# A change to a kernel

A Trainium2 kernel in raw Bass. Each change is traced through the code before it is run; then its result is given, and at the end why.

## The inputs

From the reference program:

~~~python
kernel_name = 'mk_gnn_ffn_d1_gnn_r8_3ebd99'
~~~

The reference program's inputs, by name, type and shape:

~~~text
x: float32 [6250, 256]
src: int32 [206250]
dst: int32 [206250]
edge_weight: float32 [206250]
L0_gnn_W6: float32 [256, 256]
L0_gnn_b6: float32 [256]
L0_gnn_W7: float32 [256, 256]
L0_gnn_b7: float32 [256]
L0_gnn_Wp: float32 [256, 256]
L0_gnn_bp: float32 [256]
L0_ffn_gamma: float32 [256]
L0_ffn_beta: float32 [256]
L0_ffn_Wr: float32 [256, 8]
L0_ffn_br: float32 [8]
L0_ffn_W1: float32 [8, 256, 512]
L0_ffn_b1: float32 [8, 512]
L0_ffn_W2: float32 [8, 512, 256]
L0_ffn_b2: float32 [8, 256]
~~~

## The kernel

This version passes the check below. Parts that the changes do not touch are left out, as marked.

~~~python
from contextlib import ExitStack
import concourse.bass as bass
from concourse import mybir
F32 = mybir.dt.float32
BF16 = mybir.dt.bfloat16
I32 = mybir.dt.int32
U32 = mybir.dt.uint32
ALU = mybir.AluOpType
ACT = mybir.ActivationFunctionType
AX_X = mybir.AxisListType.X
RMAX = bass.bass_isa.ReduceOp.max
P = 128
# ... lines 13 to 17 left out
GROWS = 64
# ... lines 19 to 21 left out
X_LOADS = 5
STATS_FROM = 3
PT = 2
# ... lines 25 to 27 left out
CHUNKS = 24
CT = 30
DT = CHUNKS * CT
TW = 7
LOOP_GROUPS = 96
STEP_FROM = 3
GROUP_AT = [7 * s + 2 for s in range(GPI)]
# ... lines 35 to 46 stand in the diff
def ceil_div(a, b):
    return -(-a // b)
class Links:
    def __init__(self, eng, sem):
        self.eng, self.sem, self.base, self.n = eng, sem, 0, 0
    def at(self, base):
        self.base, self.n = base, 0
        return self
    def __call__(self, ins, wait=None):
# ... lines 56 to 61 left out
def gnn_moe_kernel(nc, A):
    x, src, dst, ew = A["x"], A["src"], A["dst"], A["edge_weight"]
    out = A["out"]
    N, D = A["n_nodes"], x.shape[1]
    E8 = src.shape[1]
    NG = A["n_groups"]
    NE = A["n_experts"]
    H = A["hidden"]
    KD = D // P
    HC = H // P
    NIT = E8 // (TG * GPI)
    FULL, REM = NG // GPI, NG % GPI
    NPAIR = ceil_div(N, PT * P)
    NB = NPAIR * PT
    XB_ALL = ceil_div(N, P)
# ... lines 77 to 79 left out
    ROW = D + 1
    LAST = N - (NPAIR - 1) * PT * P
    AWID = P + TW
    KEYS = XB_ALL * TW
    MID = KEYS // 2
    G0 = DT // TG
    L1_GROUPS = NG - G0
    TAIL = L1_GROUPS - LOOP_GROUPS
    ZROWS = NB * P + P
# ... lines 89 to 92 left out
    XB = NB // X_LOADS
    with ExitStack() as ctx:
        def sb(name, shape, dt=F32):
            return ctx.enter_context(nc.sbuf_tensor(name, shape, dt))
        def sem(name):
            return ctx.enter_context(nc.semaphore(name))
        def sems(name, n):
            return [sem(f"{name}{i}") for i in range(n)]
        table = [nc.dram_tensor(f"table{i}", (XB_ALL * P, ROW), F32, kind="Internal").ap() for i in range(2)]
        zsum = [nc.dram_tensor(f"zsum{i}", (ZROWS, ROW), F32, kind="Internal").ap() for i in range(2)]
# ... lines 103 to 109 stand in the diff
        src_i = sb("src_i", [P, E8], I32)
# ... lines 111 to 121 left out
        off_i = sb("off_i", [P, DT], I32)
# ... lines 123 to 127 left out
        iota_b = sb("iota_b", [P, P], BF16)
        iota_key = sb("iota_key", [P, KEYS + 1], BF16)
        row_f = sb("row_f", [P, 1])
        ident = sb("ident", [P, P])
        zrow = sb("zrow", [P, 2, PT, ROW])
# ... lines 133 to 139 stand in the diff
        ones_b = sb("ones_b", [P, P], BF16)
        next_of = sb("next_of", [P, NE])
# ... lines 142 to 147 left out
        sd_col = sb("sd_col", [P, NB])
        rs_out = sb("rs_out", [P, NB])
# ... lines 150 to 156 left out
        GAT_W = RING * TG * ROW
# ... lines 158 to 162 left out
        XP_W = XB_ALL * ROW
# ... lines 164 to 166 left out
        arena = sb("arena", [P, GAT_W + OHK_W + PART_W + CM_W + OHL_W + OHG_W + XP_W + A_W + SC_W])
        o_ohk = GAT_W
# ... lines 169 to 173 left out
        o_a = o_xp + XP_W
        o_sc = o_a + A_W
        def area(first, words):
            return arena[:, first:first + words]
# ... lines 178 to 183 left out
        xp = area(o_xp, XP_W).rearrange("p (h n) -> p h n", h=XB_ALL)
# ... lines 185 to 213 left out
        dif = area(o_a + E8, 2 * E8)
# ... lines 215 to 220 stand in the diff
                n = 1
# ... lines 222 to 229 left out
                    return a.rearrange("p (a b c) -> p a b c", a=shape[0], b=shape[1])
# ... lines 231 to 237 stand in the diff
        b2s = l2(D)[0:NE, :]
# ... lines 239 to 252 left out
        wsel = l2(PT, 2, NE)
# ... lines 254 to 271 stand in the diff
        n_blk_i = moe(NE).bitcast(I32)
# ... lines 273 to 276 left out
        first_f = moe(P)
# ... lines 278 to 284 stand in the diff
        di_bc = slow(WIN)
# ... lines 286 to 291 left out
        bank = [ctx.enter_context(nc.psum_tensor(f"bank{i}", [P, 512], F32)) for i in range(8)]
        def split(ap, a):
            return ap.rearrange("p (a n) -> p a n", a=a)
# ... lines 295 to 297 left out
        ps_b = [bank[i][:, 0:KEYS] for i in (3, 4)]
# ... lines 299 to 305 stand in the diff
        ps_b2 = split(bank[3][:, :], PT)
        ps_lg = split(bank[7][:, 0:PT * NE], PT)
# ... lines 308 to 314 stand in the diff
        src_in, w_in, x_in, consts_in, late_in = (sem(n) for n in ("src_in", "w_in", "x_in", "consts_in", "late_in"))
        zero_made, l2_consts_in = sem("zero_made"), sem("l2_consts_in")
# ... lines 317 to 322 stand in the diff
        do_closed, clamp_made, root_made, xp_scaled = (
            sem(n) for n in ("do_closed", "clamp_made", "root_made", "xp_scaled"))
        stats_made, rows_summed, f_links = (sem(n) for n in ("stats_made", "rows_summed", "f_links"))
        f_norm, f_T, f_xT, f_mm, f_feat = (sem(n) for n in ("f_norm", "f_T", "f_xT", "f_mm", "f_feat"))
        table_in = sems("table_in", 2)
        onehot_made, parts_made, built, added = (sem(n) for n in ("onehot_made", "parts_made", "built", "added"))
        zeroed, chunk_stored = sem("zeroed"), sem("chunk_stored")
# ... lines 330 to 334 left out
        zs_ready, z_mm, zc_ready = sem("zs_ready"), sem("z_mm"), sem("zc_ready")
        z_stored = sems("z_stored", 2)
        z_in = [sems(f"z_in{L}_", 2) for L in range(2)]
        din_made, din_root, din_links = sem("din_made"), sem("din_root"), sem("din_links")
        zr_made, T_mm, h_ready = sems("zr_made", 2), sems("T_mm", 2), sems("h_ready", 2)
        p_mm, p_out, p_stored = sem("p_mm"), sem("p_out"), sem("p_stored")
        xb_in, proj_mm, ln_links, x1_ready, u_ready, z_ready, zT_mm, zT_ready = (
            sem(n) for n in ("xb_in", "proj_mm", "ln_links", "x1_ready", "u_ready", "z_ready", "zT_mm", "zT_ready"))
        lg_mm, router_links, delta_ready, tanh_ready, wf_ready, wT_mm, wT_ready = (
# ... lines 344 to 353 stand in the diff
            sem(n) for n in ("xe_T", "xe_ready", "h_mm", "gelu_done", "y_mm", "y_ready"))
        out_stored = sem("out_stored")
        slow_first, slow_links, pass_moved = sem("slow_first"), sem("slow_links"), sem("pass_moved")
        win_s, win_mm, win_done, di_made = (sem(n) for n in ("win_s", "win_mm", "win_done", "di_made"))
        e_in, e_t, e_root, e_s, e_mm, pass_mm, pass_out, pass_stored = (
            sem(n) for n in ("e_in", "e_t", "e_root", "e_s", "e_mm", "pass_mm", "pass_out", "pass_stored"))
        do_in_table, idx_in = sem("do_in_table"), sem("idx_in")
        e_gathered, rows_stored = sem("e_gathered"), sem("rows_stored")
# ... lines 362 to 365 left out
        LOADED = 10
# ... lines 367 to 375 left out
        def pair_rows(t, b):
            return t[bass.ds(b * (PT * P), PT * P), :].rearrange("(t p) n -> p t n", p=P)
        PAIRS_FROM = STATS_FROM + X_LOADS
        ONES = 2 * (FULL - PAIRS_FROM) - NPAIR
        NORM_SLOT, XT_SLOT, PRODUCT_SLOT, FEAT_SLOT = (0, 3), (3, 6), (2, 5), (5, 7)
        assert 0 <= ONES
        def degree_iterations(eng, f, between=None):
# ... lines 383 to 390 left out
            def twos(it):
                first = it * 2 - (2 * PAIRS_FROM + ONES)
# ... lines 393 to 396 left out
        def wait_apart(eng, sem_, value):
            if not isinstance(value, int):
                eng.compute_val(value)
            eng.wait_ge(iota_made, 3)
            eng.wait_ge(sem_, value)
# ... lines 402 to 441 left out
        def pair_starts():
            slot, starts = 0, []
            for b in sorted(range(NPAIR), key=lambda b: (pair_from(b), b)):
                slot = max(slot, pair_from(b))
# ... lines 446 to 448 left out
        STARTS = pair_starts()
        SLOTS = STARTS[-1][0] + PAIR_SLOTS
        STAGES_AT = [[(i, b, n - slot) for i, (slot, b) in enumerate(STARTS) if 0 <= n - slot < PAIR_SLOTS]
# ... lines 452 to 460 stand in the diff
                exp_i[0:1, first:last], [eng.engine], min_val=0, max_val=NE - 1,
                skip_runtime_bounds_check_because="exp_i is clamped to 0..7 where it is made")
            return dict(zip(range(first, last), of))
        def experts_at(eng, j, first, last, of):
            if j == first or j == WHOLE or (j - first) % LOADED == 0:
                return experts_from(eng, max(j - 1, 0), min(j + LOADED, last, WHOLE if j < WHOLE else BLOCKS))
# ... lines 467 to 474 stand in the diff
                f(n, c if c < CHUNKS else None, j, n if n < L1_GROUPS else None, STAGES_AT[n])
# ... lines 476 to 478 left out
        def _(sp):
            sp.dma_start(src_i[:, :], src).then_inc(src_in, 16)
            sp.dma_start(w_sb[:, :], ew).then_inc(w_in, 16)
            for i in range(X_LOADS):
                rows = x[i * XB * P:(i + 1) * XB * P, :].rearrange("(t p) n -> p t n", p=P)
                sp.wait_ge(dve_setup, 1)
                sp.dma_start(x_all[:, i * XB:(i + 1) * XB], rows).then_inc(x_in, 16)
# ... lines 486 to 489 left out
            zero_rows = zrow[:, 0, 0, :]
            def zero_fill(L, first):
                sp.dma_start(zsum[L][first, :], zero_rows).then_inc(z_stored[L], 16)
            sp.wait_ge(zero_made, 1)
            for L in range(2):
                for i in range(TAIL_FILLS):
                    zero_fill(L, slice(ZROWS - (i + 1) * P, ZROWS - i * P))
            end, bulk = E8 - 1, P - 16
            again = ([(dst_l, dst)],
                     [(prev_l[1:bulk + 1, :], dst[0:bulk, :]), (prev_l[bulk + 1:P, :], dst[bulk:P - 1, :]),
                      (prev_l[0:1, 1:], dst[P - 1:P, 0:end])],
# ... lines 501 to 506 left out
            for i, loads in enumerate(again):
                sp.wait_ge(f_norm, ceil_div((i + 1) * E8, PT * D))
                for t, a in loads:
                    sp.dma_start(t, a).then_inc(late_in, 16)
            for i in range(TABLE0_PARTS):
                first, last = i * XB, min((i + 1) * XB, XB_ALL)
# ... lines 513 to 515 left out
            def store_group(L, n):
                m = L * L1_GROUPS + n
                base = sp.value_load(bg_i[0:1, G0 + n:G0 + n + 1], min_val=0, max_val=ZROWS - GROWS)
# ... lines 519 to 523 left out
            def store_rows(L, c):
                base = chunk_base(c)
# ... lines 526 to 547 left out
            def store_table(b):
                sp.wait_ge(p_out, b + 1)
                if isinstance(b, int) and b == NPAIR - 1:
                    sp.dma_start(table[1][b * PT * P:, :], xp[:, XB_ALL - 1]).then_inc(p_stored, 16)
                else:
                    sp.dma_start(pair_rows(table[1], b), xp[:, bass.ds(b * PT, PT)]).then_inc(p_stored, 16)
# ... lines 554 to 558 left out
                    sp.dma_start(t, a).then_inc(l2_consts_in, 16)
# ... lines 560 to 578 stand in the diff
                for L in range(2):
# ... lines 580 to 615 left out
                def layer2_slot(n, c, j, g, stages):
                    for i, b, s in stages:
# ... lines 618 to 621 left out
                        else:
                            sp.wait_ge(z_stored[1], 16 * (ZERO_FILLS[1] + min(n, L1_GROUPS)))
                            if b in MERGED_PAIRS:
                                sp.wait_ge(zd_stored[1], 16 * CHUNKS)
# ... lines 626 to 632 left out
                        store_group(1, g)
# ... lines 634 to 646 stand in the diff
                for L in range(2):
# ... lines 648 to 675 left out
                load_l2_consts()
# ... lines 677 to 698 stand in the diff
            sp.dma_start(out[0:whole, :].rearrange("(a r) n -> a (r n)", a=PARTS_OUT),
                         acc[0:whole, :].rearrange("(a r) n -> a (r n)", a=PARTS_OUT)).then_inc(out_stored, 16)
            sp.dma_start(out[whole:N, :], acc[whole:N, :]).then_inc(out_stored, 16)
            sp.wait_ge(out_stored, 32)
        @block.gpsimd
        def _(pool):
# ... lines 705 to 710 stand in the diff
            def gathers(L, n):
# ... lines 712 to 715 left out
                for j in range(TG):
                    col = (G0 + n) * TG + j
# ... lines 718 to 729 stand in the diff
                pool.wait_ge(y_ready, j + 1)
                if j and (j >= WHOLE or j % 2 == 0):
# ... lines 732 to 738 stand in the diff
                pool.wait_ge(src_in, 16)
                pool.wait_ge(table_in[0], 16 * TABLE0_PARTS)
                for n in range(L1_GROUPS):
                    gathers(0, n)
# ... lines 743 to 758 stand in the diff
                    pool.wait_ge(src_in, 16)
                    def one(g):
                        wait_apart(pool, idx_in, (g + L * GALL) * 16 + 16)
                        for j in range(TG):
                            pool.indirect_dma_start(gat[:, 0, j, :], None, table[L],
                                                    bass.IndirectOffsetOnAxis(ap=idx[:, j:j + 1], axis=0)
# ... lines 765 to 777 stand in the diff
            dve.memset(zrow[:, 0, 0, :], 0.0).then_inc(zero_made, 1)
            dve.memset(zc[:], 0.0)
# ... lines 780 to 797 stand in the diff
            step(dve.tensor_single_scalar(src_hi_i, src_i[:, :], 7, op=ALU.logical_shift_right))
# ... lines 799 to 810 left out
            def rsqrt_of(link, var):
                v, y, a, b = (rv[:, i, 0:var.shape[-1]] for i in range(4))
                half = rvi[:, 0:var.shape[-1]]
# ... lines 814 to 888 left out
# ... lines 889 to 900 stand in the diff
# ... lines 901 to 1030 left out
            def residual_and_norms(i, slot, sent_pairs):
# ... lines 1032 to 1039 left out
                normalize(xs, x1, norm_of(ln, x1)).then_inc(u_ready, 1)
# ... lines 1041 to 1047 stand in the diff
            def by_choice(ap):
                return ap.rearrange("p t k e -> p (t k) e")
            def router(i, b, slot):
# ... lines 1051 to 1067 left out
                route(dve.tensor_scalar(wtop[:, :, 0], dlt[:, 1, :], 0.5, 0.5, ALU.mult, ALU.add))
# ... lines 1069 to 1075 stand in the diff
                link = Links(dve, mask_links)
                first = float((NPAIR - 1) * PT * P)
                link(dve.tensor_scalar(valid, tok[:, NB - PT:NB], float(N), None, ALU.is_lt))
                link(dve.tensor_scalar(trash, tok[:, NB - PT:NB], TRASH - first, None, ALU.add))
                link(dve.scalar_tensor_tensor(out=idx_f[:, :, 0], in0=trash, scalar=-1.0, in1=valid, op0=ALU.mult,
                                              op1=ALU.mult))
# ... lines 1082 to 1088 stand in the diff
                dve.wait_ge(wT_mm, i + 1)
                place(dve.tensor_tensor(pos, ps_rank[:, 0:PT], bc_mid(next_of[:, :], PT), ALU.add), wait_apart)
                dve.tensor_tensor(next_of[:, :], next_of[:, :], ps_rank[:, PT], ALU.add)
                place(dve.tensor_tensor(chosen, chosen, pos.unsqueeze(2).broadcast_to([P, PT, 2, NE]), ALU.mult))
# ... lines 1093 to 1099 stand in the diff
            def pair_stage(i, b, s, slot, turn, sent_pairs):
                if s == 0:
                    scale_pair(1, b, i, slot, turn, i, False)
                if s == 1:
                    residual_and_norms(i, slot, sent_pairs)
                if s == 2:
                    router(i, b, slot)
# ... lines 1107 to 1112 stand in the diff
                if n == 4 * CHUNKS:
# ... lines 1114 to 1118 left out
                for i, b, s in stages:
# ... lines 1120 to 1133 stand in the diff
                link(dve.tensor_copy(n_blk_i, n_blk))
# ... lines 1135 to 1148 left out
                link(dve.scalar_tensor_tensor(out=first_f[:, 0:n], in0=at, scalar=float(P), in1=first_f[:, 0:n],
# ... lines 1150 to 1156 stand in the diff
                    link(dve.tensor_scalar(taken, taken, float(n), 0.0, ALU.add, ALU.max))
# ... lines 1158 to 1165 left out
            def block_weights(j, e):
                if j >= W1_RING:
                    dve.wait_ge(h_mm, j - W1_RING + 1)
                dve.tensor_copy(w1_e[:, j % W1_RING].rearrange("p k h -> p (k h)"),
                                w1_sb[:, bass.ds(e, 1)].rearrange("p a n -> p (a n)")).then_inc(w1_made, 1)
            def weights_ready():
                dve.wait_ge(w1_in, 16 * NE)
            def experts(first, last):
                of = None
                for j in range(first, last):
                    of = experts_at(dve, j, first, last, of)
                    block_weights(j, of[j])
            def weights_at(n):
                js = blocks_at(n)
                experts(js[0] + (2 if js[0] else 0), js[-1] + 3)
            def slow_layer(L):
                first, link, E_STEPS = Links(dve, slow_first), Links(dve, slow_links), 8
# ... lines 1183 to 1260 left out
            with dve.Else():
# ... lines 1262 to 1268 left out
                slow_layer(0)
# ... lines 1270 to 1286 stand in the diff
                r, n = s % RING, it * GPI + s
# ... lines 1288 to 1458 left out
            for s in range(REM):
# ... lines 1460 to 1465 stand in the diff
                for c in range(2):
# ... lines 1467 to 1532 left out
        def _(pe):
# ... lines 1534 to 1594 left out
                last.then_inc(z_mm, 1)
# ... lines 1596 to 1601 stand in the diff
                                            ident[:, :])
# ... lines 1603 to 1645 left out
            def second_bias(i):
                pe.wait_ge(wT_ready, i + 1)
                pe.wait_ge(x1_ready, i + 1)
# ... lines 1649 to 1654 stand in the diff
                if s == 2:
# ... lines 1656 to 1661 stand in the diff
                if s == 2:
                    logits(i)
                if s == 3:
                    second_bias(i)
            def layer2_slot(n, c, j, g, stages):
# ... lines 1667 to 1681 left out
                for i, _, s in stages[:1]:
                    stage_last(i, s)
# ... lines 1684 to 1689 stand in the diff
                if n == L1_GROUPS:
                    pe.wait_ge(zs_ready, 2 * L1_GROUPS)
                    pe.wait_ge(zc_ready, 2 * L1_GROUPS)
                    pe.wait_ge(zcd_ready[1], CHUNKS)
# ... lines 1694 to 1699 left out
                for i, _, s in stages[-1:]:
                    stage_first(i, i % 2, s)
# ... lines 1702 to 1707 stand in the diff
                    pe.wait_ge(xe_ready, j)
# ... lines 1709 to 1754 left out
            with pe.If(bad < 1):
# ... lines 1756 to 1782 left out
                    tail_pair(b)
# ... lines 1784 to 1789 stand in the diff
                for L in range(2):
# ... lines 1791 to 1810 left out
                    if L == 0:
                        with pe.Fori(0, NPAIR) as b:
# ... lines 1813 to 1822 stand in the diff
                for j in range(FRONT):
                    of = experts_at(pe, j, 0, FRONT, of)
                    block_step(j, of)
            of = None
            for j in range(FRONT, BLOCKS):
                of = experts_at(pe, j, FRONT, BLOCKS, of)
                block_step(j, of)
            block_down(BLOCKS - 1, of[BLOCKS - 1])
def kernel(**inputs):
# ... lines 1832 to 1837 left out
    ne, _, h = a["L0_ffn_W1"].shape
# ... lines 1839 to 1847 left out
    xp = np.zeros((rows, d), a["x"].dtype)
# ... lines 1849 to 1866 left out
    aps.update(n_nodes=n, n_groups=n_groups, n_experts=ne, hidden=h)
# ... lines 1868 to 1870 left out
~~~

## The check

Each version is built for the chip and then run in the instruction-level simulator with its race detector on. The run must end, and the outputs must be finite and agree with the reference within bounds. A version can fail by a data race, a semaphore race, a deadlock, NaN or inf, wrong values, a read of memory that it has not written, or a refusal by the build. The simulator fills memory that was never written with NaN and refuses most reads of bytes that still belong to an earlier tile.

## Change 1, to the kernel above

~~~diff
--- before.py
+++ after.py
@@ -35,12 +35,11 @@
 COMBINE_AFTER = 3
 EARLY_PAIRS, LOOP_PAIRS, TAIL_FROM = 9, 22, 4
 MERGED_PAIRS = 10, 11
-PAIR_SLOTS, PAIR_EVERY = 4, 3
+PAIR_SLOTS, PAIR_EVERY = 6, 3
 CAP = 6400
-PAY = 265
-XB_RING, W1_RING = 5, 4
-BLOCKS, LATE_PAIRS, PER_SLOT, FILL_FROM = 105, 2, 2, 40
-SEND_LAG = 5
+PAY = 264
+XB_RING, W1_RING, AHEAD = 8, 4, 6
+BLOCKS, LATE_PAIRS, PER_SLOT = 105, 2, 2
 PARTS_OUT = 16
 TINY_EW = 2.0 ** -15
 HUGE_EW = 2.0 ** 40
@@ -103,7 +102,8 @@
         rows_of = nc.dram_tensor("rows_of", (GALL * P, TG * ROW), F32, kind="Internal").ap()
         chunks = nc.dram_tensor("chunks", (CHUNKS * P, XB_ALL * AWID), F32, kind="Internal").ap()
         FILL, TRASH = NE * CAP, NE * CAP + P
-        sorted_x = nc.dram_tensor("sorted_x", (TRASH + PT * P, PAY), F32, kind="Internal").ap()
+        PLACES, LAST_ROWS = NE * CAP // P, XB_ALL * P - P
+        rows_x = nc.dram_tensor("rows_x", (NB * P, PAY), F32, kind="Internal").ap()
         acc = nc.dram_tensor("acc", (NB * P, D), F32, kind="Internal").ap()
         w_sb = sb("w_sb", [P, E8])
         rel = sb("rel", [P, E8])
@@ -133,7 +133,8 @@
         zr_all = sb("zr_all", [P, 2 * PT * D])
         zr = zr_all[:, :].rearrange("p (a t n) -> p a t n", a=2, t=PT)
         hT = sb("hT", [P, KD, PT * P])
-        pay0 = sb("pay0", [P, PAY])
+        iota_col = sb("iota_col", [P, PLACES], BF16)
+        no_part = sb("no_part", [1, P], BF16)[:, :]
         tok_i = sb("tok_i", [P, NB], I32)
         tok = sb("tok", [P, NB])
         tri = sb("tri", [P, P], BF16)
@@ -215,6 +216,7 @@
         iota_i = area(o_a, P).bitcast(I32)
         row_i = area(o_a + P, 1).bitcast(I32)
         key_i = area(o_a + 2 * P, KEYS).bitcast(I32)
+        col_n = area(o_a + 2 * P + KEYS, PLACES).bitcast(I32)
         def taker(first, last):
             at = [first]
             def take(*shape):
@@ -231,7 +233,6 @@
                 return a
             return take
         zx = taker(o_ohk, o_cm)(2, PT, PAY)
-        zx_i = area(o_ohk, 2 * PT * PAY).bitcast(I32).rearrange("p (a t n) -> p a t n", a=2, t=PT)
         l2 = taker(o_sc, o_sc + SC_W)
         wp = l2(KD, D)
         wr = l2(KD, NE)
@@ -254,18 +255,27 @@
         either = l2(PT * NE // 2).bitcast(BF16).rearrange("p (t e) -> p t e", t=PT)
         pos = l2(PT, NE)
         idx_f = l2(PT, 2)
-        idx_i = l2(2, PT, 2).bitcast(I32)
+        idx_i = l2(PT, 2).bitcast(I32)
+        col_i = l2(PT, 2).bitcast(I32)
+        lo_i = l2(PT, 2).bitcast(I32)
+        col_f = l2(PT, 2)
+        lo_t = l2(PT, 2)
+        tile_part = l2(PT)
+        row_part = l2(PT, 2)
+        oh_col = off_i[:, 0:PLACES].bitcast(BF16).rearrange("p (k n) -> p k n", k=2)
+        oh_part = off_i[:, PLACES:PLACES + 2 * P].bitcast(BF16).rearrange("p (k i n) -> p k i n", k=2, i=2)
         valid = l2(PT)
         trash = l2(PT)
         moe = taker(o_xp, o_sc)
         w1_sb = moe(NE, KD * H)
         w2_sb = moe(NE, HC * D)
         o_w1e = o_xp + NE * (KD * H + HC * D)
-        o_xe = o_w1e + W1_RING * KD * H + 2 * HC * P
         w1_e = moe(W1_RING, KD, H)
         hs = moe(2, HC, P)
         xe = moe(XB_RING, PAY)
-        row_e = area(o_xe, XB_RING * PAY).bitcast(I32).rearrange("p (r n) -> p r n", r=XB_RING)[:, :, PAY - 1:PAY]
+        row_e = moe(BLOCKS).bitcast(I32)
+        listed = moe(PLACES + 1).bitcast(I32)
+        last_row = moe(1)
         xeT = moe(2, KD, P)
         ye = moe(2, D)
         n_blk = moe(NE)
@@ -278,7 +288,6 @@
         exp_f = moe(P)
         first_i = moe(P).bitcast(I32)
         exp_i = moe(P).bitcast(I32)
-        fill_i = moe(NE).bitcast(I32)
         slow = taker(o_a + 6 * E8, o_sc)
         wbase = slow(1)
         relw = slow(TG)
@@ -299,7 +308,7 @@
         ps_ap = bank[2][:, 0:ROW]
         ps_seg = bank[0][:, 0:ROW]
         ps_z = bank[1][0:GROWS, 0:ROW]
-        ps_T = split(bank[6][:, :], KD)
+        ps_T = split(bank[4][:, :], KD)
         ps_f = split(bank[7][:, :], PT)
         ps_proj = split(bank[3][:, :], PT)
         ps_zT = split(bank[4][:, :], KD)
@@ -308,7 +317,8 @@
         ps_wT = split(bank[7][0:NE, P:(1 + PT) * P], PT)
         ps_rank = split(bank[4][:, 0:(PT + 1) * NE], PT + 1)
         ps_xe = split(bank[0][:, 0:KD * P], KD)
-        ps_h = [split(bank[i][:, :], HC) for i in (2, 5)]
+        ps_h = [split(bank[i][:, :], HC) for i in (2, 6)]
+        ps_list = bank[5][:, 0:PLACES]
         ps_y = bank[1][:, 0:D]
         ps_win = bank[5][:, 0:WIN]
         ps_pass = bank[0][0:WIN, 0:ROW]
@@ -317,6 +327,7 @@
         iota_made, dve_setup, src_made = sem("iota_made"), sem("dve_setup"), sem("src_made")
         part_made, rest_made = sem("part_made"), sem("rest_made")
         bad_made, bad_shared, setup_done = sem("bad_made"), sem("bad_shared"), sem("setup_done")
+        scale_made = sem("scale_made")
         scalars_made, late_used = sem("scalars_made"), sem("late_used")
         hi_ready, oh_made = sem("hi_ready"), sem("oh_made")
         squares_ready, act_lo_ready, deg_free = sem("squares_ready"), sem("act_lo_ready"), sem("deg_free")
@@ -344,10 +355,11 @@
             sem(n) for n in ("lg_mm", "router_links", "delta_ready", "tanh_ready", "wf_ready", "wT_mm", "wT_ready"))
         b2_mm, acc_ready, acc_stored, place_links, placed, mask_links = (
             sem(n) for n in ("b2_mm", "acc_ready", "acc_stored", "place_links", "placed", "mask_links"))
-        sent = sem("sent")
+        x_stored, hot_ready, list_mm = sem("x_stored"), sem("hot_ready"), sem("list_mm")
+        list_closed, list_copied, last_row_made = sem("list_closed"), sem("list_copied"), sem("last_row_made")
         w1_in, w2_in = sem("w1_in"), sem("w2_in")
-        count_links, counted, pay0_made, filled = (
-            sem(n) for n in ("count_links", "counted", "pay0_made", "filled"))
+        count_links, counted, row_made = (
+            sem(n) for n in ("count_links", "counted", "row_made"))
         xe_in = sems("xe_in", XB_RING)
         w1_made, y_added = sem("w1_made"), sems("y_added", 2)
         xe_T, xe_ready, h_mm, gelu_done, y_mm, y_ready = (
@@ -452,9 +464,9 @@
                      for n in range(SLOTS)]
         WHOLE = 2 * ceil_div((NPAIR - LATE_PAIRS) * PT * P * 2 - NE * (2 * P - 1), 2 * P)
         FRONT = PER_SLOT * (SLOTS - L1_GROUPS)
-        LISTED_AT = STARTS[NPAIR - LATE_PAIRS - 1][0] + PAIR_SLOTS - 1
-        assert STARTS[-1][1] == NPAIR - 1 and LISTED_AT + 2 * SEND_LAG - PAIR_SLOTS - 2 < L1_GROUPS + 1
-        assert 4 * CHUNKS < LISTED_AT and FRONT + XB_RING < FILL_FROM and FILL_FROM + NE < WHOLE
+        LISTED_AT = STARTS[NPAIR - LATE_PAIRS - 1][0] + 3
+        COPIED_AT = LISTED_AT + 3
+        assert STARTS[-1][1] == NPAIR - 1 and 4 * CHUNKS < LISTED_AT and COPIED_AT < L1_GROUPS and WHOLE % 2 == 0
         def experts_from(eng, first, last):
             eng.wait_ge(counted, 1 if last <= WHOLE else 2)
             _, of = nc.values_load_multi_w_load_instructions(
@@ -467,8 +479,6 @@
             return of
         def blocks_at(n):
             return range(PER_SLOT * (n - L1_GROUPS), PER_SLOT * (n - L1_GROUPS + 1)) if n >= L1_GROUPS else range(0)
-        SENDS_AT = [[(i, n - slot - SEND_LAG) for i, (slot, b) in enumerate(STARTS) if n - slot - SEND_LAG in (0, 1)]
-                    for n in range(SLOTS + SEND_LAG)]
         def layer2_slots(f):
             for n in range(SLOTS):
                 c, j = n // 4, n % 4
@@ -560,19 +570,12 @@
             def load_x(i, b):
                 sp.wait_ge(x1_ready, i)
                 sp.dma_start(xin, pair_rows(x, b)).then_inc(xb_in, 16)
+            def store_x(i, b, slot):
+                sp.wait_ge(wf_ready, i + 1)
+                sp.dma_start(pair_rows(rows_x, b), zx[:, slot]).then_inc(x_stored, 16)
             def store_acc(i, b):
                 sp.wait_ge(acc_ready, i + 1)
                 sp.dma_start(pair_rows(acc, b), xs).then_inc(acc_stored, 16)
-            def load_block(j):
-                first = sp.value_load(first_i[0:1, j:j + 1], min_val=0, max_val=FILL)
-                if j >= XB_RING:
-                    sp.wait_ge(y_added[(j - XB_RING) % 2], 16 * ((j - XB_RING) // 2 + 1))
-                sp.dma_start(xe[:, j % XB_RING], sorted_x[bass.ds(first, P), :]).then_inc(xe_in[j % XB_RING], 16)
-            def first_blocks():
-                sp.wait_ge(counted, 1)
-                sp.wait_ge(sent, 16 * 2 * PT * (NPAIR - LATE_PAIRS))
-                for j in range(XB_RING):
-                    load_block(j)
             bad = flag(sp)
             with sp.If(bad < 1):
                 base = chunk_base(CHUNKS - 1)
@@ -634,13 +637,9 @@
                     if n == 4 * CHUNKS - 1:
                         merge_rows(1)
                         store_rows(1, CHUNKS - 1)
-                    if n == L1_GROUPS:
-                        first_blocks()
-                    for j in blocks_at(n):
-                        if j >= PER_SLOT:
-                            load_block(j - PER_SLOT + XB_RING)
                     for i, b, s in stages:
-                        if s == PAIR_SLOTS - 1:
+                        if s == 3:
+                            store_x(i, b, i % 2)
                             store_acc(i, b)
                 layer2_slots(layer2_slot)
             with sp.Else():
@@ -677,22 +676,8 @@
                 with sp.Fori(0, NPAIR) as b:
                     load_pair(1, b, 0, b, b)
                     load_x(b, b)
+                    store_x(b, b, 0)
                     store_acc(b, b)
-                first_blocks()
-                for j in range(PER_SLOT, FRONT):
-                    load_block(j - PER_SLOT + XB_RING)
-            for j in range(FRONT - PER_SLOT + XB_RING, BLOCKS):
-                if j == FILL_FROM:
-                    sp.wait_ge(sent, 16 * 2 * PT * NPAIR)
-                    sp.wait_ge(pay0_made, 1)
-                    sp.wait_ge(counted, 2)
-                    sp.dma_start(sorted_x[FILL:FILL + P, :], pay0[:, :]).then_inc(filled, 16)
-                if FILL_FROM <= j < FILL_FROM + NE:
-                    end = sp.value_load(fill_i[0:1, j - FILL_FROM:j - FILL_FROM + 1], min_val=0, max_val=FILL)
-                    sp.dma_start(sorted_x[bass.ds(end, P), :], pay0[:, :]).then_inc(filled, 16)
-                if j == WHOLE:
-                    sp.wait_ge(filled, 16 * (1 + NE))
-                load_block(j)
             for i in range(2):
                 sp.wait_ge(y_added[i], 16 * ((BLOCKS + 1 - i) // 2))
             whole = N // PARTS_OUT * PARTS_OUT
@@ -705,6 +690,7 @@
             pool.iota(iota_i, pattern=[[1, P]], base=0, channel_multiplier=0).then_inc(iota_made, 1)
             pool.iota(row_i, pattern=[[0, 1]], base=0, channel_multiplier=1).then_inc(iota_made, 1)
             pool.iota(tok_i[:, :], pattern=[[P, NB]], base=0, channel_multiplier=1).then_inc(iota_made, 1)
+            pool.iota(col_n, pattern=[[1, PLACES]], base=-(PLACES // 2), channel_multiplier=0).then_inc(iota_made, 1)
             pool.iota(key_i, pattern=[[1, KEYS]], base=-MID, channel_multiplier=0).then_inc(iota_made, 1)
             pool.wait_ge(bad_made, 1)
             pool.partition_all_reduce(bad_all[:, :], bad_f[:, 7:8], P, RMAX).then_inc(bad_shared, 1)
@@ -718,12 +704,15 @@
                     pool.indirect_dma_start(gat[:, r, j, :], None, table[L],
                                             bass.IndirectOffsetOnAxis(ap=src_i[:, col:col + 1], axis=0)
                                             ).then_inc(gathered[r], 16)
-            def send(i, slot, q):
-                wait_apart(pool, placed, i + 1)
-                if q == 0 or not isinstance(i, int) or i == NPAIR - 1:
-                    wait_apart(pool, sent, (i * (2 * PT) + q) * 16)
-                pool.indirect_dma_start(sorted_x, bass.IndirectOffsetOnAxis(
-                    ap=idx_i[:, slot, q // 2, q % 2:q % 2 + 1], axis=0), zx[:, slot, q // 2, :], None).then_inc(sent, 16)
+            def take_block(j):
+                if j in (0, WHOLE):
+                    pool.wait_ge(x_stored, 16 * (NPAIR if j else NPAIR - LATE_PAIRS))
+                pool.wait_ge(row_made, j + 1)
+                if j >= XB_RING:
+                    pool.wait_ge(y_ready, j - XB_RING + 1)
+                pool.indirect_dma_start(xe[:, j % XB_RING], None, rows_x,
+                                        bass.IndirectOffsetOnAxis(ap=row_e[:, j:j + 1], axis=0)
+                                        ).then_inc(xe_in[j % XB_RING], 16)
             def add_block(j):
                 if j in (0, WHOLE):
                     pool.wait_ge(acc_stored, 16 * (NPAIR if j else NPAIR - LATE_PAIRS))
@@ -732,7 +721,7 @@
                     for i in range(2):
                         if (j + 1 - i) // 2:
                             pool.wait_ge(y_added[i], 16 * ((j + 1 - i) // 2))
-                pool.indirect_dma_start(acc, bass.IndirectOffsetOnAxis(ap=row_e[:, j % XB_RING], axis=0),
+                pool.indirect_dma_start(acc, bass.IndirectOffsetOnAxis(ap=row_e[:, j:j + 1], axis=0),
                                         ye[:, j % 2], None, compute_op=ALU.add).then_inc(y_added[j % 2], 16)
             bad = flag(pool)
             with pool.If(bad < 1):
@@ -743,16 +732,6 @@
                 pool.wait_ge(p_stored, 16 * NPAIR)
                 for n in range(L1_GROUPS):
                     gathers(1, n)
-                    for i, half in SENDS_AT[n]:
-                        for q in range(half * PT, half * PT + PT):
-                            send(i, i % 2, q)
-                for n in range(L1_GROUPS, SLOTS):
-                    for j in blocks_at(n):
-                        add_block(j)
-                    for i, _, s in STAGES_AT[n]:
-                        if s == PAIR_SLOTS - 1:
-                            for q in range(2 * PT):
-                                send(i, i % 2, q)
             with pool.Else():
                 for L in range(2):
                     pool.wait_ge(do_in_table, 16 * (L + 1))
@@ -765,13 +744,17 @@
                                                     ).then_inc(e_gathered, 16)
                     with pool.Fori(0, GALL) as g:
                         one(g)
-                with pool.Fori(0, NPAIR) as b:
-                    for q in range(2 * PT):
-                        send(b, 0, q)
-                for j in range(FRONT):
-                    add_block(j)
-            for j in range(FRONT, BLOCKS):
+            for j in range(AHEAD):
+                take_block(j)
+            for j in range(BLOCKS):
                 add_block(j)
+                if j >= WHOLE:
+                    ahead = (j + AHEAD,)
+                else:
+                    ahead = (j + AHEAD - 1, j + AHEAD) if j % 2 else ()
+                for a in ahead:
+                    if a < BLOCKS:
+                        take_block(a)
         @block.vector
         def _(dve):
             step = Links(dve, dve_setup)
@@ -780,18 +763,18 @@
             dve.memset(zcd[:], 0.0)
             dve.memset(eps[:, :], 1e-12)
             dve.memset(zero[:, :], 0.0)
-            dve.memset(pay0[:, :], 0.0)
             dve.memset(ones_b[:, :], 1.0)
+            dve.memset(no_part, 0.0)
             dve.memset(bad_f[:, :], 0.0)
-            dve.wait_ge(iota_made, 4)
+            dve.wait_ge(iota_made, 5)
             dve.tensor_copy(iota_f[:, :], iota_i)
             dve.tensor_copy(iota_b[:, :], iota_i)
             dve.tensor_copy(iota_key[:, 0:KEYS], key_i)
+            dve.tensor_copy(iota_col[:, :], col_n)
             step(dve.tensor_copy(row_f[:, :], row_i))
             dve.tensor_copy(tok[:, :], tok_i[:, :])
             dve.tensor_scalar(next_of[:, :], iota_f[:, 0:NE], float(CAP), None, ALU.mult)
             dve.tensor_scalar(tri[:, :], iota_f[:, :], row_f[:, 0:1], None, ALU.is_gt)
-            dve.tensor_scalar(pay0[:, PAY - 1:PAY].bitcast(I32), row_f[:, :], float(N), None, ALU.add).then_inc(pay0_made, 1)
             step(dve.tensor_scalar(ident[:, :], iota_f[:, :], row_f[:, 0:1], None, ALU.is_equal))
             dve.tensor_copy(iota_rep, bc_in(iota_f[:, :], TI))
             dve.wait_ge(src_in, 16)
@@ -889,12 +872,7 @@
             step(dve.tensor_reduce(do_col[:, :], ps_do.rearrange("p (i h) -> p h i", i=3), AX_X, ALU.add))
             dve.tensor_scalar(sd_col[:, :], do_col[:, :], 0.5, None, ALU.max).then_inc(clamp_made, 1)
             dve.wait_ge(root_made, 1)
-            step(dve.reciprocal(rs_out[:, :], sd_col[:, :]))
-            dve.wait_ge(f_feat, NPAIR)
-            for h in range(XB_ALL):
-                last = dve.tensor_scalar(xp[:, h, 0:D], xp[:, h, 0:D], rs_out[:, h:h + 1], None, ALU.mult)
-                if h % XB == XB - 1 or h == XB_ALL - 1:
-                    last.then_inc(xp_scaled, 1)
+            dve.reciprocal(rs_out[:, :], sd_col[:, :]).then_inc(scale_made, 1)
             dve.wait_ge(late_in, 16 * N_LATE)
             dve.memset(prev_l[0:1, 0:1], -1)
             by_q = dst_l.rearrange("p (q t) -> p q t", t=TQ)
@@ -1041,7 +1019,7 @@
                 dve.wait_ge(u_ready, i + 1)
                 y = norm_of(ln, xs)
                 if sent_pairs is not None:
-                    wait_apart(dve, sent, sent_pairs * (16 * 2 * PT))
+                    wait_apart(dve, x_stored, sent_pairs * 16)
                 normalize(zx[:, slot, :, 0:D], xs, y).then_inc(z_ready, 1)
             ROUTER_STEPS = 9
             route = Links(dve, router_links)
@@ -1069,7 +1047,6 @@
                 route(dve.tensor_scalar(wtop[:, :, 1], dlt[:, 1, :], -0.5, 0.5, ALU.mult, ALU.add))
                 route(dve.tensor_tensor(by_choice(wsel), by_choice(chosen),
                                         bc_in(wtop.rearrange("p t k -> p (t k)"), NE), ALU.mult))
-                dve.tensor_copy(zx_i[:, slot, :, PAY - 1], tok[:, bass.ds(b * PT, PT)])
                 route(dve.tensor_tensor(zx[:, slot, :, D:D + NE], wsel[:, :, 0, :], wsel[:, :, 1, :], ALU.add))
                 dve.tensor_copy(dlt[:, 0, 0:1], dlt[:, 1, 0:1]).then_inc(wf_ready, 1)
             def mask_rows():
@@ -1082,7 +1059,7 @@
                 link(dve.tensor_tensor(trash, trash, idx_f[:, :, 0], ALU.add))
                 both = chosen.rearrange("p t k e -> p t (k e)")
                 link(dve.tensor_tensor(both, both, bc_in(valid, 2 * NE), ALU.mult))
-            PLACE_STEPS = 3
+            PLACE_STEPS = 7
             place = Links(dve, place_links)
             def places(i, b, slot):
                 place.at(i * PLACE_STEPS)
@@ -1093,7 +1070,43 @@
                 place(dve.tensor_reduce(idx_f.rearrange("p t k -> p (t k)"), by_choice(chosen), AX_X, ALU.add))
                 if isinstance(b, int) and b == NPAIR - 1:
                     place(dve.tensor_tensor(idx_f, idx_f, trash.unsqueeze(2).broadcast_to([P, PT, 2]), ALU.add))
-                dve.tensor_copy(idx_i[:, slot], idx_f).then_inc(placed, 1)
+                place(dve.tensor_copy(idx_i, idx_f))
+                dve.tensor_single_scalar(col_i, idx_i, 7, op=ALU.logical_shift_right)
+                place(dve.tensor_single_scalar(lo_i, idx_i, P - 1, op=ALU.bitwise_and))
+                dve.tensor_scalar(col_f, col_i, float(-(PLACES // 2)), None, ALU.add)
+                place(dve.tensor_copy(lo_t, lo_i))
+                dve.tensor_scalar(row_part, lo_t, -1.0, row_f[:, 0:1], ALU.mult, ALU.add)
+                place(dve.tensor_scalar(tile_part, tok[:, bass.ds(b * PT, PT)], row_f[:, 0:1], float(-LAST_ROWS),
+                                        ALU.subtract, ALU.add))
+                dve.tensor_copy(next_of[:, 0:1], next_of[:, 0:1]).then_inc(placed, 1)
+            def one_hots(i, t):
+                wait_apart(dve, list_mm, i * 2 + t)
+                for k in range(2):
+                    dve.tensor_scalar(oh_col[:, k], iota_col[:, :], col_f[:, t, k:k + 1], None, ALU.is_equal)
+                    dve.tensor_scalar(oh_part[:, k, 0], iota_b[:, :], lo_t[:, t, k:k + 1], tile_part[:, t:t + 1],
+                                      ALU.is_equal, ALU.mult)
+                    last = dve.tensor_scalar(oh_part[:, k, 1], iota_b[:, :], lo_t[:, t, k:k + 1],
+                                             row_part[:, t, k:k + 1], ALU.is_equal, ALU.mult)
+                last.then_inc(hot_ready, 1)
+            def copy_list():
+                dve.tensor_scalar(last_row, row_f[:, :], float(LAST_ROWS), None, ALU.add).then_inc(last_row_made, 1)
+                dve.wait_ge(last_row_made, 1)
+                dve.tensor_copy(listed[:, PLACES:], last_row)
+                dve.wait_ge(list_closed, 1)
+                dve.tensor_scalar(listed[:, 0:PLACES], ps_list, last_row[:, 0:1], None, ALU.add).then_inc(list_copied, 1)
+                dve.wait_ge(list_copied, 1)
+            def complete_list():
+                dve.wait_ge(list_closed, 2)
+                dve.tensor_tensor(listed[:, 0:PLACES], listed[:, 0:PLACES], ps_list, ALU.add).then_inc(list_copied, 1)
+                dve.wait_ge(list_copied, 2)
+            def block_rows(first, last):
+                for f in range(first, last, LOADED):
+                    n = min(LOADED, last - f)
+                    _, of = nc.values_load_multi_w_load_instructions(
+                        first_i[0:1, f:f + n], [mybir.EngineType.DVE], min_val=0, max_val=PLACES,
+                        skip_runtime_bounds_check_because="first_i is clamped to the last column where it is made")
+                    for j in range(n):
+                        dve.tensor_copy(row_e[:, f + j:f + j + 1], listed[:, bass.ds(of[j], 1)]).then_inc(row_made, 1)
             def first_output(i):
                 dve.wait_ge(b2_mm, i + 1)
                 dve.tensor_tensor(xs, x1, ps_b2, ALU.add).then_inc(acc_ready, 1)
@@ -1107,6 +1120,8 @@
                 if s == 3:
                     places(i, b, slot)
                     first_output(i)
+                if s >= 4:
+                    one_hots(i, s - 4)
             def layer2_slot(n, c, j, g, stages):
                 if n + 1 < L1_GROUPS:
                     next_matrix(1, n + 1)
@@ -1120,14 +1135,19 @@
                     pair_stage(i, b, s, i % 2, i // 2, i - 1 if i > 1 else None)
                 if n == LISTED_AT:
                     list_whole()
+                if n == COPIED_AT:
+                    dve.wait_ge(counted, 1)
+                    copy_list()
+                    block_rows(0, 2 * LOADED)
+                if n >= L1_GROUPS:
+                    js = blocks_at(n)
+                    block_rows(js[0] + 2 * LOADED, js[-1] + 2 * LOADED + 1)
             def block_table(first, n, scratch, link):
                 whole = first == 0
                 passed, jumps = (area(scratch[i], NE * n).rearrange("p (e j) -> p e j", e=NE) for i in range(2))
                 at = iota_f[:, 0:n]
                 if whole:
                     link(dve.tensor_scalar(list_from, iota_f[:, 0:NE + 1], float(CAP), None, ALU.mult))
-                else:
-                    dve.tensor_copy(fill_i, next_of[:, :])
                 link(dve.tensor_tensor(n_blk, next_of[:, :], list_from[:, 0:NE], ALU.subtract))
                 if not whole:
                     link(dve.tensor_scalar(n_blk, n_blk, float(P - 1), None, ALU.add))
@@ -1150,7 +1170,7 @@
                                               op0=ALU.mult, op1=ALU.add))
                 link(dve.tensor_scalar(first_f[:, 0:n], first_f[:, 0:n], list_from[:, 0:1], None, ALU.add))
                 dve.tensor_scalar(exp_i[:, first:first + n], exp_f[:, 0:n], float(NE - 1), None, ALU.min)
-                dve.tensor_scalar(first_i[:, first:first + n], first_f[:, 0:n], float(FILL), None, ALU.min
+                dve.tensor_scalar(first_i[:, first:first + n], first_f[:, 0:n], float(FILL), 1.0 / P, ALU.min, ALU.mult
                                   ).then_inc(counted, 1)
                 if whole:
                     link(dve.scalar_tensor_tensor(out=taken, in0=ends, scalar=-1.0, in1=n_blk, op0=ALU.mult, op1=ALU.add))
@@ -1270,17 +1290,30 @@
                 with dve.Fori(0, NPAIR) as b:
                     scale_pair(0, b, b, 0, b, b, True)
                 slow_layer(1)
-                with dve.Fori(0, NPAIR - 1) as b:
+                with dve.Fori(0, NPAIR - LATE_PAIRS) as b:
                     for s in range(PAIR_SLOTS):
                         pair_stage(b, b, s, 0, b, b)
-                for s in range(PAIR_SLOTS):
-                    pair_stage(NPAIR - 1, NPAIR - 1, s, 0, NPAIR - 1, NPAIR - 1)
                 list_whole()
+                copy_list()
+                for i in range(NPAIR - LATE_PAIRS, NPAIR):
+                    for s in range(PAIR_SLOTS):
+                        pair_stage(i, i, s, 0, i, i)
+                dve.wait_ge(counted, 1)
+                block_rows(0, FRONT + 2 * LOADED)
                 weights_ready()
                 experts(0, FRONT + 2)
             list_rest()
             dve.wait_ge(counted, 2)
-            experts(FRONT + 2, BLOCKS)
+            made, of = FRONT + 2 * LOADED, None
+            for j in range(FRONT + 2, BLOCKS):
+                of = experts_at(dve, j, FRONT + 2, BLOCKS, of)
+                block_weights(j, of[j])
+                if made < BLOCKS and j + 2 * LOADED > made:
+                    last = min(made + LOADED, WHOLE if made < WHOLE else BLOCKS)
+                    if made == WHOLE:
+                        complete_list()
+                    block_rows(made, last)
+                    made = last
         @block.scalar
         def _(act):
             def act_one_hots(it, s):
@@ -1460,6 +1493,11 @@
                 act_one_hots(FULL, s)
             act.wait_ge(clamp_made, 1)
             act.activation(sd_col[:, :], sd_col[:, :], ACT.Sqrt).then_inc(root_made, 1)
+            act.wait_ge(scale_made, 1)
+            for h in range(XB_ALL):
+                last = act.activation(xp[:, h, 0:D], xp[:, h, 0:D], ACT.Copy, scale=rs_out[:, h:h + 1])
+                if h % XB == XB - 1 or h == XB_ALL - 1:
+                    last.then_inc(xp_scaled, 1)
             bad = flag(act)
             with act.If(bad < 1):
                 act.wait_ge(late_used, 1)
@@ -1596,6 +1634,8 @@
             def pair_T(L, b, slot):
                 pe.wait_ge(zr_made[L], b + 1)
                 pe.wait_ge(h_ready[L], b)
+                if L:
+                    pe.wait_ge(placed, b)
                 for t in range(PT):
                     for k in range(KD):
                         last = pe.transpose(ps_T[:, k, t * P:(t + 1) * P], zr[:, slot, t, k * P:(k + 1) * P],
@@ -1649,6 +1689,19 @@
                 for t in range(PT):
                     last = pe.matmul(ps_b2[:, t], wT[:, t], b2s, start=True, stop=True)
                 last.then_inc(b2_mm, 1)
+            def open_list():
+                pe.matmul(ps_list, no_part, iota_col[0:1, :], start=True, stop=False)
+            def close_list():
+                pe.matmul(ps_list, no_part, iota_col[0:1, :], start=False, stop=True).then_inc(list_closed, 1)
+            def reopen_list():
+                pe.wait_ge(list_copied, 1)
+                open_list()
+            def list_tile(i, t):
+                wait_apart(pe, hot_ready, i * 2 + t + 1)
+                for k in range(2):
+                    for part in range(2):
+                        last = pe.matmul(ps_list, oh_part[:, k, part], oh_col[:, k], start=False, stop=False)
+                last.then_inc(list_mm, 1)
             def stage_first(i, slot, s):
                 if s == 0:
                     pair_T(1, i, slot)
@@ -1656,6 +1709,8 @@
                     normed_T(i, slot)
                 if s == 3:
                     ranks(i, slot)
+                if s >= 4:
+                    list_tile(i, s - 4)
             def stage_last(i, s):
                 if s == 0:
                     project(i, 1, wp, ps_proj)
@@ -1684,6 +1739,9 @@
                 for i, _, s in stages[1:]:
                     stage_first(i, i % 2, s)
                     stage_last(i, s)
+                if n == COPIED_AT - 1:
+                    close_list()
+                    reopen_list()
             def tail_slot(n, stages):
                 first, second = blocks_at(n)
                 of = experts_from(pe, max(first - 1, 0), second + 1)
@@ -1702,6 +1760,8 @@
                 block_step(second, of)
                 for i, _, s in stages[-1:]:
                     stage_last(i, s)
+                if n == SLOTS - 1:
+                    close_list()
             def block_T(j):
                 pe.wait_ge(xe_in[j % XB_RING], 16 * (j // XB_RING) + 16)
                 if j:
@@ -1784,6 +1844,7 @@
                 project(NPAIR - 1, 0, w7, ps_f)
                 pe.wait_ge(p_out, NPAIR)
                 pe.wait_ge(l2_consts_in, 16 * N_L2)
+                open_list()
                 layer2_slots(layer2_slot)
             with pe.Else():
                 pe.wait_ge(late_used, 3)
@@ -1813,10 +1874,18 @@
                             pair_T(0, b, 0)
                             project(b, 0, w7, ps_f)
                 pe.wait_ge(l2_consts_in, 16 * N_L2)
-                with pe.Fori(0, NPAIR) as b:
+                open_list()
+                with pe.Fori(0, NPAIR - LATE_PAIRS) as b:
                     for s in range(PAIR_SLOTS):
                         stage_first(b, 0, s)
                         stage_last(b, s)
+                close_list()
+                reopen_list()
+                for i in range(NPAIR - LATE_PAIRS, NPAIR):
+                    for s in range(PAIR_SLOTS):
+                        stage_first(i, 0, s)
+                        stage_last(i, s)
+                close_list()
                 pe.wait_ge(w2_in, 16 * NE)
                 block_T(0)
                 of = None
~~~

### Trace

1. Hunks in order.
- Constants: PAIR_SLOTS 4 to 6, PAY 265 to 264, XB_RING 5 to 8, AHEAD 6; SEND_LAG and FILL_FROM go.
- DRAM: `sorted_x` becomes `rows_x` (NB*P, PAY). PLACES = 8*6400/128 = 400, and `LAST_ROWS = XB_ALL * P - P`.
- SBUF: `pay0` out; `iota_col`, `no_part`, `listed`, `last_row`, `row_e` per block, index scratch in `l2`, one-hots over `off_i`.
- PSUM: `ps_T` bank 6 to 4, `ps_h` (2,5) to (2,6), new `ps_list` in bank 5.
- Semaphores: `x_stored`, `hot_ready`, `list_mm`, `list_closed`, `list_copied`, `last_row_made`, `row_made`, `scale_made`; `sent`, `filled`, `pay0_made` go.
- SP: `store_x` added, block loads and zero-row fills removed. Pool: `take_block` gathers, scatters removed.
- DVE: places as column and partition, one-hots, list copy. ACT: scales `xp`. PE: list matmuls.

2. Sizes. `store_table` writes `table[1][b * PT * P:, :]` from the single tile `xp[:, XB_ALL - 1]` for the last pair. The table has XB_ALL*P rows, so XB_ALL = 2*(NPAIR-1)+1 = NB-1. X_LOADS = 5 with `XB = NB / 5` and KEYS = 7*XB_ALL within a 512-word bank fit NB = 50, NPAIR = 25, XB_ALL = 49. Then LAST_ROWS = 48*128 = 6144, KEYS = 343. PLACES is 400 fp32 columns, inside one bank.

3. Is the place arithmetic exact? `tile_part` = 128*tile - 6144, a multiple of 128 with at most 48 steps, exact in bf16. `row_part` = row - lo lies within ±127, also exact. `iota_col` runs from -200 to 199, exact. Adding `last_row` = 6144 + p at partition p = lo gives 128*tile + row, the token. Filled places are correct. A masked row goes to TRASH or beyond, column 401 or 402, outside `iota_col`, so it matches nothing.

4. Does the accumulation in bank 5 keep its bits? `open_list` starts with zeros over 128 partitions and all 400 columns; later matmuls use start=False. The Trainium skill (PSUM) says a first matmul clears the whole bank's bits, so another group there would break it. Printed users of bank 5 are `ps_win`, on the slow path, and `ps_list`; `ps_h` left it. `reopen_list` waits `list_copied` 1, so DVE's read precedes the second start. Lines 295 to 305 are partly left out.

5. In layer 2, bank 4 now holds `ps_T`, `ps_zT` and `ps_rank`. Pair i at stage 3 meets pair i+1 at stage 0. `pe.wait_ge(placed, b)` holds `pair_T(1, b)` until pair b-1's ranks were read, because `placed` is DVE's last step of `places`. DVE handles the older pair first in its slot, so that wait can be satisfied.

6. Could PE and DVE block at COPIED_AT? PE waits `list_copied` 1 at the end of slot COPIED_AT-1; DVE copies at the end of slot COPIED_AT, after its stages. That hangs if DVE's slot needs PE work from COPIED_AT. `pair_from` and DVE's lines 1114 to 1118 are left out, so no deadlock can be shown.

7. One-hots: `one_hots(i, t)` waits `list_mm` 2i+t, so the one-tile buffers are free; `list_tile` waits `hot_ready` 2i+t+1. Counts match for i = 0, t = 0 (0, then 1) and i = 24, t = 1 (49, then 50).

8. Ring of `xe`: after `add_block(j)` Pool issues j+6. `take_block(8)` waits `y_ready` 1, already met. `row_e` has its own column per block, so `add_block` reads unchanged indices. `row_made` j+1 precedes each gather. Legal and ordered.

9. `x_stored`: DVE for pair i waits 16*(i-1), which proves stores 0 to i-2. Store i-1 may already be in flight, since `store_x` waits only `wf_ready`. Removed `send` waited for all earlier sends at q == 0; `store_x` has no such wait. The skill's DMA page warns that two DMAs in flight on one semaphore can satisfy a count together. Does `store_acc(i-1)` close it? Pair i's reuse of `xs` presumably waits for that store, but those lines are left out, and completion is not FIFO per issuing engine. This remains a possible semaphore race.

10. Empty places. The old padding was `pay0`: zero payload, row N + p. Now an empty place keeps only `last_row`, row 6144 + p, and column PLACES is `last_row` too. Are those padding rows? XB_ALL = ceil(N/128) = 49 means 6144 < N, so tile 48 holds N-6144 real tokens. The tile that is all padding is tile 49, which is not chosen.

11. What does a padding entry add? `take_block` gathers `rows_x[6144+p]`, whose columns D to D+NE hold that token's router weights, written in `router` and stored by `store_x`. `add_block` then adds into `acc` row 6144+p. For a real token that chose the block's expert, the weight is nonzero and its FFN term is added again.

12. Are there such entries? A total of 2N entries needs about 2N/128 plus some 4 partial blocks, near 101 for N near 6250; BLOCKS is 105. The surplus blocks have `first_i` clamped to FILL/P = 400, the all-padding column, and `exp_i` clamped to 7. Each adds expert 7's output once more to every real token of tile 48 that chose expert 7, so together several times over. Partial last blocks name such tokens too, at their empty places, for their own experts. The surplus blocks are separate, serialised accumulates, so their terms sum. The removed `filled` writes were what kept padding weightless; no printed mask replaces them.

13. Remaining: `xp` scaling moved to ACT waits `scale_made`; the removed wait `f_feat` NPAIR is not repeated there. ACT's preceding lines are left out, so whether ACT itself made the features cannot be read.

14. Ranking: the double-counted tail tokens follow on every schedule once surplus or partial blocks exist. The shared `x_stored` count would come first if the detector treats SP stores as unordered, but that is less certain. The forecast is finite, wrong values in rows from 6144 up.

Verdict before the run: it gives wrong values (chance of passing: 22 in 100).

### Result

The version failed with a data race.

~~~text
RaceCondition: Single-core race (core 0)
WRITE(arena) without proper synchronization with prior op READ(arena) which is DVE instruction #7486, but this WRITE is only synchronized with DVE instructions through #7483.
Prior Instruction I-32929 : DVE TensorCopy out=[dt.int32@arena_set+33584:[[39315, 128], [1, 1]]] in=[dt.int32@arena_set:R[DVE_tmp_32934][[39315, 128], [1, 1]]]  update:S[row_made]++1
Current Instruction I-32988 : DVE TensorTensor wait:S[list_closed]>=2 out=[dt.int32@arena_set+33613:[[39315, 128], [1, 400]]] in=[dt.int32@arena_set+33613:[[39315, 128], [1, 400]], dt.float32@bank5_set:[[512, 128], [1, 400]]] op=AluOpType.add  update:S[list_copied]++1
~~~

## Trying a fix

The prior read, DVE #7486, is a `block_rows` copy out of `listed` that raises `row_made`. The write is the add in `complete_list`, synchronized with DVE only through #7483. Its wait, `list_closed` 2, concerns PE, so the newest copies may still be reading the 400 columns being rewritten. The new `complete_list` set this off. It is reached at `made == WHOLE`, when exactly `WHOLE` copies were issued, so waiting `row_made` for `WHOLE` covers every reader and needs no new semaphore. `copy_list` has no earlier readers. Hidden behind it stands the padding fault of steps 10 to 12: with N above 6144, `last_row` names real tokens, which also can repeat within one accumulate. `XB_ALL * P` names tile 49, stored but never output.

~~~diff
--- before.py
+++ after.py
@@ -103,5 +103,5 @@
         chunks = nc.dram_tensor("chunks", (CHUNKS * P, XB_ALL * AWID), F32, kind="Internal").ap()
         FILL, TRASH = NE * CAP, NE * CAP + P
-        PLACES, LAST_ROWS = NE * CAP // P, XB_ALL * P - P
+        PLACES, LAST_ROWS = NE * CAP // P, XB_ALL * P
         rows_x = nc.dram_tensor("rows_x", (NB * P, PAY), F32, kind="Internal").ap()
         acc = nc.dram_tensor("acc", (NB * P, D), F32, kind="Internal").ap()
@@ -1098,4 +1098,5 @@
             def complete_list():
                 dve.wait_ge(list_closed, 2)
+                dve.wait_ge(row_made, WHOLE)
                 dve.tensor_tensor(listed[:, 0:PLACES], listed[:, 0:PLACES], ps_list, ALU.add).then_inc(list_copied, 1)
                 dve.wait_ge(list_copied, 2)
~~~

The wait counts only increments already issued by DVE, so it orders the last copies before the add and cannot deadlock. With base 6272 the padding indices end at 6399, inside both NB*P-row tensors; `tile_part` stays a multiple of 128 with at most 49 steps, exact in bf16. Padding occurs only in blocks from `WHOLE` on, after all stores. Risks are non-finite data in tile 49, the shared `x_stored` count, and left-out lines. Passing is more likely than not. Chance of passing: 77 in 100.

The patched version passed the check.

The passing run confirms that the `row_made` wait removes the reported race; the patched version was not run on a chip. The wait is a real ordering, on a count that DVE's own copies raise. The `LAST_ROWS` edit agrees with the printed arithmetic, but no run tested it alone or showed wrong values. The forecast's "Padding occurs only in blocks from `WHOLE` on" rests partly on left-out lines of `block_table`.

## Why change 1 failed

The rule comes from the message: to the checker, DVE program order alone does not order a write after a compute instruction's read. Before the change there was no `listed`; the row number travelled in the payload that each block loaded, so no such list was rewritten in place.

The Trainium skill measures stale same-engine read-after-write on VectorE. Here the order is write after read. The `WHOLE` bound counts only full blocks of the earlier pairs, so the second list adds 0 to the columns read, and the write puts back the same value. Part of `block_table` is left out.

For the second fault, which no run showed, the rule is that a padding index must repeat no other index within one accumulate, and must name a row that is never output or carry no weight. The removed `pay0` fills gave padding zero weight and rows from `N` on.

On a chip. Only the checker objects to this; by the code and the pages no harm to the result on a chip follows (not run).

The trace in hindsight. No step visited `complete_list`. Step 6 followed `copy_list` and step 8 the readers of `row_e`, concluding "Legal and ordered", but the readers of `listed` before its second write were never listed. Step 8 also misstates the schedule: for j below `WHOLE`, Pool issues j+5 and j+6 after odd j only, which leaves its ring conclusion as it was.

Steps 10 to 12 name a second fault, and the printed code supports it. The first run stopped before any output comparison, and the patched version changes `LAST_ROWS` together with the wait, so wrong values were never seen in a run. Step 14's forecast leaves the race on `listed` out altogether.

Step 9's doubt about `x_stored` is not confirmed. The patched version leaves those stores and waits as they were and passes; that settles nothing for a chip.

To carry over. When a change updates an SBUF list in place, list every earlier read of it, on the writing engine as well as on others, register-indexed copies included. Find the ordering that covers each of them; for reads by DVE's own compute instructions, such as these copies, the checker does not accept DVE program order.
